# Graph network layers with pairwise distance-weighted aggregation over an adjacency matrix

A Trainium2 kernel in raw Bass, and a series of changes to it. Each change is traced through the code, then its result is given.

The 26 node tiles form seven column chunks, and the kernel streams the adjacency matrix through an eight-slot `ring` for three phases. The middle phase walks 98 pairs of a chunk A and a row tile J. For each pair the tensor engine forms distances and denominators in PSUM banks 4 and 5, the scalar, vector and gpsimd engines turn them into `hb`, and gpsimd and the vector engine multiply `hb` and its transpose by adjacency tiles for the aggregation matmuls. Every compute engine runs its own loop of turns, in which turn s handles several pairs at different stages. Only semaphores order the engines; the pair steps post one count per pair or per mirrored pair, and `HUSE` and `HB` assign banks 6 and 7 to the transposes of `hb` and of the moving rows in `rf`.

## The inputs

The reference program's inputs, by name, type and shape:

~~~text
x: float32 [3327, 64]
adj: float32 [3327, 3327]
L0_gnn_W: float32 [64, 128]
L1_gnn_weight: float32 [64, 64]
L1_gnn_bias: float32 [64]
L2_gnn_W: float32 [128, 64]
L2_gnn_b: float32 [64]
L3_gnn_weight: float32 [64, 64]
L3_gnn_bias: float32 [64]
~~~

## The kernel

This version passes the check below. Parts that the changes do not touch are left out, as marked.

~~~python
import concourse.bass as bass
from concourse import mybir
from contextlib import ExitStack
import numpy as np
P = 128
N = 3327
NT = (N + P - 1) // P
NPAD = NT * P
C = 64
CA = C + 1
CW = 4
W = CW * P
CHUNKS = [(t, min(CW, NT - t)) for t in range(0, NT, CW)]
NC = len(CHUNKS)
NQ = NT // 2
SPLIT = 3
MAX_NEIGH = 100
LN_EPS = 1e-5
MIN_NORM = 1e-15
TANH_CLIP = 1.0 - 1e-05
LN_FLOOR = 1e-18
OFF_ID, OFF_TRI = 0, P
(OFF_W0X, OFF_W0N, OFF_W2X, OFF_W2N, OFF_B1, OFF_B2, OFF_B3, OFF_W1, OFF_W3,
 NPAR) = (2 * P + i * C for i in range(10))
KG = C + 2
BP = 96
NBP = SPLIT * SPLIT
KR = BP + NBP
DVE_Q = (3, 7, 11)
POOL_Q = tuple(q for q in range(NQ) if q not in DVE_Q)
RING = 8
MK = 5
MR = 2 * MK
WR = 4
def adj_resnorm_program(nc, adjT, xin, xTin, params, out):
    f32, bf16 = mybir.dt.float32, mybir.dt.bfloat16
    u8, i16 = mybir.dt.uint8, mybir.dt.int16
    ALU, ACT, AX = mybir.AluOpType, mybir.ActivationFunctionType, mybir.AxisListType.X
    PAIRS = [(A, J, min(nt, J - I0 + 1), min(nt, J - I0)) for A, (I0, nt) in enumerate(CHUNKS) for J in range(I0, NT)]
    NP_ = len(PAIRS)
    FIRST = [min(k for k, p in enumerate(PAIRS) if p[0] == A) for A in range(NC)]
    LAST = [max(k for k, p in enumerate(PAIRS) if p[0] == A) for A in range(NC)]
    MIRRORS = [sum(1 for p in PAIRS[:k + 1] if p[3]) for k in range(NP_)]
    FLUSH = [(A, max(t, I0 + 1), min(t + CW, NT)) for A, (I0, _) in enumerate(CHUNKS) for t in range(I0, NT, CW)]
    FLUSH_AT = [max(k for k, p in enumerate(PAIRS) if p[0] == A and p[1] < hi) for A, lo, hi in FLUSH]
    FLUSH_OF = {(p[0], p[1]): min(f for f in range(len(FLUSH)) if FLUSH_AT[f] >= k) for k, p in enumerate(PAIRS)}
    SIDE = [(FLUSH_AT[f] + 6, 0, f) for f in range(len(FLUSH))]
    for A in range(NC):
        turns = (6, 7, 8, 10, 11, 12, 13) if A < NC - 3 else (6, 6, 7, 7, 7, 8, 9)
        SIDE += [(LAST[A] + turn, 1 + i, A) for i, turn in enumerate(turns)]
        if A + 1 < NC:
            SIDE += [(FIRST[A] + 1 + i, 8 + i, A + 1) for i in range(3)]
    SIDE.sort()
    LOOP = NP_ + 5
    def side_work(s, steps):
        for turn, step, c in SIDE:
            if step in steps and (turn == s or (s == LOOP - 1 and turn > s)):
                steps[step](c)
    LOADS = [("c", c, q) for c in range(NC) for q in range(NQ)]
    L1_BASE = len(LOADS)
    LOADS += [("p", k, 0) for k in range(NP_)]
    L2_BASE = len(LOADS)
    LOADS += [("c", c, q) for c in range(NC) for q in range(NQ)]
    ARRIVE, count = [], [0] * RING
    for n, (kind, k, _) in enumerate(LOADS):
        count[n % RING] += 32 if kind == "p" and PAIRS[k][3] else 16
        ARRIVE.append(count[n % RING])
    HUSE = [("m", 0)]
    for s in range(LOOP):
        if 0 <= s - 3 < NP_ and PAIRS[s - 3][3]:
            HUSE.append(("h", s - 3))
        side_work(s, {9: lambda A: HUSE.append(("m", A))})
    HB = {use: 6 + i % 2 for i, use in enumerate(HUSE)}
    ctx = ExitStack()
    with ctx:
        def sb(name, shape, dt=f32):
            return ctx.enter_context(nc.sbuf_tensor(name, shape, dt))
        def sem(name):
            return ctx.enter_context(nc.semaphore(name))
        def wait(eng, s, v):
            if v > 0:
                eng.wait_ge(s, v)
        par = sb("par", [P, NPAR])
        XA = sb("XA", [P, NT, CA])
        XB = sb("XB", [P, NT, CA])
        w8 = sb("w8", [P, NT, NPAD], u8)
# ... lines 87 to 90 left out
        scratch = sb("scratch", [P, 17, W])
        pb = sb("pb", [P, 2 * CW * C + 2 * CW * KR + CW * CA])
        parts = sb("parts", [P, SPLIT, NT], bf16)
        tri = sb("tri", [P, P], bf16)
# ... lines 95 to 100 left out
        PS = ctx.enter_context(nc.psum_tensor("PS", [P, 8, W], f32))
        ident = par[:, OFF_ID:OFF_ID + P]
        b_all = lambda off, nt: par[:, off:off + C].unsqueeze(1).to_broadcast([P, nt, C])
        deg, dcl, rdeg0, rdeg2, x2, Bv, coef, Bc, n2, nrm, mean, var, std, rstd, sdot, Av = (
            small[:, i, :] for i in range(16))
        factor = lambda J: gramM[BP:KR, J * P:J * P + P // 2].bitcast(bf16)
        factorX = lambda A, w: gramX[BP:KR, A % 2, 0:w // 2].bitcast(bf16)
        d2b = [scratch[:, i, :] for i in (0, 1, 15)]
        rb = [scratch[:, i, :] for i in (2, 3, 4, 16)]
        tb = d2b
        lpb = [scratch[:, i, :] for i in (5, 6)]
        lmb = [scratch[:, i, :] for i in (7, 8)]
        hb = [scratch[:, i, :] for i in (9, 10)]
        kdb = [scratch[:, i, :] for i in (11, 12)]
        ktb = [scratch[:, i, :] for i in (13, 14)]
# ... lines 116 to 119 left out
        WB = NT * P // 2
# ... lines 121 to 126 left out
        sq = pb[:, CW * C:2 * CW * C].rearrange("p (t c) -> p t c", c=C)
        rf = pb[:, 2 * CW * C:2 * CW * C + 2 * CW * KR].rearrange("p (t a c) -> p t a c", a=2, c=KR)
        pv = pb[:, 2 * CW * C + 2 * CW * KR:].rearrange("p (t c) -> p t c", c=CA)
        sqall = scratch[:, :, :].rearrange("p a w -> p (a w)")[:, 0:NT * C].rearrange("p (t c) -> p t c", c=C)
        s_par, s_x, s_xTin, s_out = sem("s_par"), sem("s_x"), sem("s_xTin"), sem("s_out")
# ... lines 132 to 136 left out
        S_ = {st: {n: sem(f"{n}{st}") for n in ("grp", "accT", "z", "var", "std", "feat", "x2", "fac", "new", "xT", "xTc",
# ... lines 138 to 145 left out
        def bc(ap, nt, c=C):
            return ap.unsqueeze(2).to_broadcast([P, nt, c])
        slot = lambda n: ring[:, n % RING, :]
        WACT = [I for I in range(NT) if I % 3 == 2]
        WDVE = [I for I in range(NT) if I % 3 != 2]
        G3 = CHUNKS
        def summed(g):
            c, q = divmod(g, NQ)
            if q in POOL_Q:
                return s_sump, c * (len(POOL_Q) - 1) + max(POOL_Q.index(q), 1)
            return s_sumd, c * len(DVE_Q) + DVE_Q.index(q) + 1
        @block.sync
        def _(sp):
            sp.dma_start(XA[:, :, 0:C], xin).then_inc(s_x, 16)
            sp.dma_start(par[:, :], params).then_inc(s_par, 16)
            for n, (kind, k, q) in enumerate(LOADS):
# ... lines 162 to 164 left out
                if m >= 0:
                    mk, mi, mq = LOADS[m]
                    if mk == "p":
                        wait(sp, s_kd, mi + 1)
                        wait(sp, s_kt, MIRRORS[mi])
                    elif m < L1_BASE:
                        wait(sp, s_mask, m + 1)
# ... lines 172 to 175 left out
                if kind == "c":
# ... lines 177 to 179 left out
                    src = adjT[J0 * P:(J0 + 2) * P, I0 * P:(I0 + nt) * P].rearrange("(j p) w -> p j w", p=P)
                    sp.dma_start(dst, src).then_inc(s_ld[n % RING], 16)
                else:
                    A, J, nb, nm = PAIRS[k]
# ... lines 184 to 186 left out
                    if nm:
                        dst = slot(n)[:, W:W + nm * P].rearrange("p (b f) -> p b f", f=P)
                        src = adjT[I0 * P:(I0 + nm) * P, J * P:(J + 1) * P].rearrange("(b p) f -> p b f", p=P)
                        sp.dma_start(dst, src).then_inc(s_ld[n % RING], 16)
            for g, (I0, nt) in enumerate(G3):
                wait(sp, s_o3, g + 1)
                sp.dma_start(out[:, I0:I0 + nt, :], XA[:, I0:I0 + nt, 0:C]).then_inc(s_out, 16)
            wait(sp, s_out, 16 * len(G3))
        def arrived(eng, n):
            wait(eng, s_ld[n % RING], ARRIVE[n])
        def tiles():
            for c in range(NC):
                for u in range(NT):
                    yield c * NT + u, c, u, NT - 1 - u
        @block.gpsimd
        def _(pool):
# ... lines 203 to 207 left out
            for c in range(NC):
# ... lines 209 to 214 left out
                for q in POOL_Q[1:]:
                    arrived(pool, c * NQ + q)
                    nc.gpsimd.tensor_tensor(sums, load(0) if q == 1 else sums, load(q), ALU.add).then_inc(s_sump, 1)
                    wait(pool, *summed(c * NQ + q))
            for s in range(NP_ + 3):
                k = s - 2
                if 0 <= k < NP_:
                    w = PAIRS[k][2] * P
                    wait(pool, s_l, k + 1)
                    nc.gpsimd.tensor_tensor(lpb[k % 2][:, 0:w], lpb[k % 2][:, 0:w], lmb[k % 2][:, 0:w],
                                       ALU.subtract).then_inc(s_L, 1)
                k = s - 3
                if 0 <= k < NP_:
                    w = PAIRS[k][2] * P
                    wait(pool, s_h, k + 1)
                    arrived(pool, L1_BASE + k)
                    wait(pool, s_agg, k - 1)
                    nc.gpsimd.tensor_tensor(kdb[k % 2][:, 0:w], hb[k % 2][:, 0:w], slot(L1_BASE + k)[:, 0:w],
                                       ALU.mult).then_inc(s_kd, 1)
        @block.vector
        def _(dve):
            chain = [0]
            def link(ins):
                chain[0] += 1
                ins.then_inc(s_dve, 1)
                dve.wait_ge(s_dve, chain[0])
            v = nc.vector
            def centre(y, lo, hi):
                link(v.reduce_sum(mean[:, lo:hi], y, AX))
                link(v.tensor_scalar(mean[:, lo:hi], mean[:, lo:hi], 1.0 / C, None, ALU.mult))
                return v.tensor_tensor(y, y, bc(mean[:, lo:hi], hi - lo), ALU.subtract)
            def norm_first(y, s, lo, hi, done):
                link(centre(y, lo, hi))
                link(v.tensor_tensor(s, y, y, ALU.mult))
                v.reduce_sum(var[:, lo:hi], s, AX).then_inc(done, 1)
            def norm_last(y, dst, lo, hi):
                link(v.reciprocal(rstd[:, lo:hi], std[:, lo:hi]))
                return v.tensor_tensor(dst, y, bc(rstd[:, lo:hi], hi - lo), ALU.mult)
            def column_sums(c):
                w = 2 * CHUNKS[c][1] * P
                wait(dve, s_sumd, (c + 1) * len(DVE_Q))
                wait(dve, s_sump, (c + 1) * (len(POOL_Q) - 1))
                v.tensor_tensor(sum_dve[c % 2][:, 0:w], sum_dve[c % 2][:, 0:w], sum_pool[c % 2][:, 0:w], ALU.add).then_inc(s_sum, 1)
            def post_b(st, c):
# ... lines 259 to 261 left out
                X = XA[:, I0:hi, 0:C]
# ... lines 263 to 287 left out
            def post_c(st, c):
                I0, nt = CHUNKS[c]
                hi = I0 + nt
                q = S_[st]
                y, s = yb[:, 0:nt, :], sq[:, 0:nt, :]
                new = XB[:, I0:hi, 0:C]
                wait(dve, q["std"], c + 1)
                norm_last(y, new, I0, hi).then_inc(q["feat"], 1)
            def factor_parts(c):
                I0, nt = CHUNKS[c]
                hi = I0 + nt
                B, r = Bv[:, I0:hi], Av[:, I0:hi]
                wait(dve, S_[0]["x2"], c + 1)
                link(v.tensor_scalar(B, x2[:, I0:hi], -1.0, 1.0, ALU.mult, ALU.add))
                link(v.tensor_copy(parts[:, 0, I0:hi], B))
# ... lines 303 to 310 left out
            def support(c):
                I0, nt = CHUNKS[c]
                wait(dve, S_[2]["sup"], c + 1)
                z = PS[:, 4, 0:nt * C].rearrange("p (t c) -> p t c", c=C)
                y, s = yb[:, 0:nt, :], sq[:, 0:nt, :]
                sc = float(2 ** (127 - MAX_NEIGH))
                link(v.tensor_scalar(y, z, sc, None, ALU.mult))
                link(v.tensor_copy(s3[:, I0:I0 + nt, 0, :], y))
                link(v.tensor_tensor(s, y, s3[:, I0:I0 + nt, 0, :], ALU.subtract))
                link(v.tensor_copy(s3[:, I0:I0 + nt, 1, :], s))
                v.tensor_tensor(s3[:, I0:I0 + nt, 2, :], s, s3[:, I0:I0 + nt, 1, :],
                                ALU.subtract).then_inc(s_x1, 1)
# ... lines 323 to 328 left out
            def hooks(st, c, q):
                if c < 0:
                    return
                if q == 3 and st == 0:
                    column_sums(c)
                if q == 6:
                    post_b(st, c)
                if q == 8:
                    post_c(st, c)
                if q == 10 and st == 0:
                    factor_parts(c)
                if q == 10 and st == 2:
                    support(c)
            def mask(g):
                if g >= NC * NQ:
                    return
                c, q = divmod(g, NQ)
                w = CHUNKS[c][1] * P
                arrived(dve, g)
                wait(dve, s_cnt, 2 * (g - MK) + 2)
                v.tensor_scalar(maskb[g % MK][:, :, 0:w],
                                slot(g).rearrange("p (j w) -> p j w", j=2)[:, :, 0:w],
                                0.0, None, ALU.not_equal).then_inc(s_mask, 1)
            NG = NC * NQ
            mask(0)
            for g in range(NG):
# ... lines 355 to 370 left out
                if q in DVE_Q:
                    sums = sum_dve[c % 2][:, 0:2 * w].rearrange("p (j w) -> p j w", j=2)
                    load = slot(g).rearrange("p (j w) -> p j w", j=2)[:, :, 0:w]
                    if q == DVE_Q[0]:
                        wait(dve, S_[0]["z"], c - 1)
                        v.tensor_copy(sums, load).then_inc(s_sumd, 1)
                    else:
                        wait(dve, s_sumd, summed(g)[1] - 1)
                        v.tensor_tensor(sums, sums, load, ALU.add).then_inc(s_sumd, 1)
# ... lines 380 to 382 left out
            wait(dve, S_[0]["new"], NC)
            link(v.tensor_scalar(dcl[:, :], deg[:, :], 1e-8, None, ALU.max))
            link(v.reciprocal(dcl[:, :], dcl[:, :]))
            link(v.tensor_scalar(coef[:, :], Bv[:, :], MIN_NORM, 0.5, ALU.max, ALU.mult))
            link(v.tensor_tensor(coef[:, :], coef[:, :], dcl[:, :], ALU.mult))
            v.tensor_tensor(Bc[:, :], Bv[:, :], coef[:, :], ALU.mult).then_inc(s_go1, 1)
            def gram_rows(A):
                I0, nt = CHUNKS[A]
                hi = I0 + nt
                wait(dve, s_mT, A)
                v.tensor_copy(rf[:, 0:nt, 1, 0:C], XB[:, I0:hi, 0:C])
                v.tensor_copy(rf[:, 0:nt, 1, C + 1:KG], x2[:, I0:hi].unsqueeze(2))
                rows = rf[:, 0:nt, 1, BP:KR].rearrange("p t (a b) -> p t a b", b=SPLIT)
                for i in range(SPLIT):
                    last = v.tensor_copy(rows[:, :, :, i], bc(parts[:, i, I0:hi], nt, SPLIT))
                last.then_inc(s_rf, 1)
            def flush(f):
                A, lo, hi = FLUSH[f]
                if lo >= hi:
                    return
                wait(dve, s_agg, FLUSH_AT[f] + 1)
                wait(dve, s_fl, f)
                src = PS[C:2 * C, 2 + f % 2, (lo % CW) * P:(lo % CW + hi - lo) * P]
                dst = mirror[C:2 * C, lo * P:hi * P]
                if A == 0:
                    v.tensor_copy(dst, src).then_inc(s_fl, 1)
                else:
                    v.tensor_tensor(dst, src, dst, ALU.add).then_inc(s_fl, 1)
            def aggregate(A):
                lo, nt = CHUNKS[A]
                hi = lo + nt
                X = XB[:, lo:hi, 0:C]
                rows = PS[:, A % 2, 0:nt * P].rearrange("p (t a c) -> p t a c", a=2, c=C)
                V, U = pv[:, 0:nt, 0:C], pv[:, 0:nt, C:CA]
# ... lines 417 to 421 left out
                link(v.tensor_reduce(pv[:, 0:nt, 0:1], pv[:, 0:nt, 1:C], AX, ALU.add, negate=True))
                link(v.tensor_tensor(p1, V, X, ALU.mult))
                link(v.reduce_sum(sdot[:, lo:hi], p1, AX))
                link(v.scalar_tensor_tensor(Av[:, lo:hi].unsqueeze(2), sdot[:, lo:hi].unsqueeze(2), -2.0, U, ALU.mult, ALU.add))
                link(v.tensor_tensor(Av[:, lo:hi], Av[:, lo:hi], coef[:, lo:hi], ALU.mult))
                link(v.tensor_tensor(p1, X, bc(Av[:, lo:hi], nt), ALU.mult))
                link(v.tensor_tensor(p2, V, bc(Bc[:, lo:hi], nt), ALU.mult))
                v.tensor_tensor(p2, p2, p1, ALU.subtract).then_inc(s_pagg, 1)
            def tangent(A):
                lo, nt = CHUNKS[A]
                hi = lo + nt
                z = PS[:, A % 2, 0:nt * C].rearrange("p (t c) -> p t c", c=C)
                wait(dve, s_pz, A + 1)
                link(v.tensor_tensor(XA[:, lo:hi, 0:C], z, b_all(OFF_B1, nt), ALU.add))
                link(v.tensor_tensor(yb[:, 0:nt, :], XA[:, lo:hi, 0:C], XA[:, lo:hi, 0:C], ALU.mult))
                link(v.reduce_sum(n2[:, lo:hi], yb[:, 0:nt, :], AX))
                v.memset(sdot[:, lo:hi], 0.0).then_inc(s_pzr, 1)
            steps = {0: flush, 3: aggregate, 7: tangent, 8: gram_rows}
            gram_rows(0)
            for s in range(LOOP):
                k = s - 1
                if 0 <= k < NP_:
                    w = PAIRS[k][2] * P
                    wait(dve, s_r, k + 1)
                    v.tensor_tensor(tb[k % 3][:, 0:w], d2b[k % 3][:, 0:w], rb[k % 4][:, 0:w], ALU.mult).then_inc(s_t, 1)
                    wait(dve, s_t, k + 1)
                    v.tensor_scalar(tb[k % 3][:, 0:w], tb[k % 3][:, 0:w], TANH_CLIP, None, ALU.min).then_inc(s_a, 1)
                k = s
                if k < NP_:
                    w = PAIRS[k][2] * P
                    wait(dve, s_D, k + 1)
                    wait(dve, s_relu, k + 1)
                    wait(dve, s_h, k - 3)
                    v.scalar_tensor_tensor(rb[k % 4][:, 0:w], PS[:, 4 + k % 2, 0:w], MIN_NORM, d2b[k % 3][:, 0:w],
                                           ALU.max, ALU.mult).then_inc(s_v, 1)
                k = s - 3
                if 0 <= k < NP_:
                    w = PAIRS[k][2] * P
                    wait(dve, s_L, k + 1)
                    wait(dve, s_kd, k - 1)
                    wait(dve, s_hT, MIRRORS[k - 2] if k >= 2 else 0)
                    v.tensor_tensor(hb[k % 2][:, 0:w], lpb[k % 2][:, 0:w], rb[k % 4][:, 0:w], ALU.mult).then_inc(s_h, 1)
                k = s - 4
                if 0 <= k < NP_ and PAIRS[k][3]:
                    wm = PAIRS[k][3] * P
                    wait(dve, s_hT, MIRRORS[k])
                    arrived(dve, L1_BASE + k)
                    wait(dve, s_agg, k - 1)
                    v.tensor_tensor(ktb[k % 2][:, 0:wm], PS[:, HB[("h", k)], 0:wm],
                                    slot(L1_BASE + k)[:, W:W + wm], ALU.mult).then_inc(s_kt, 1)
                side_work(s, steps)
            Y = XA[:, :, 0:C]
            wait(dve, s_nrm, 1)
            v.tensor_scalar(nrm[:, :], nrm[:, :], MIN_NORM, None, ALU.max).then_inc(s_v1, 1)
            wait(dve, s_v1, 1)
            link(v.reciprocal(Av[:, :], nrm[:, :]))
            wait(dve, s_th, 1)
            link(v.tensor_tensor(Av[:, :], Av[:, :], sdot[:, :], ALU.mult))
            link(v.tensor_tensor(Y, Y, bc(Av[:, :], NT), ALU.mult))
            link(v.tensor_tensor(Y, Y, XB[:, :, 0:C], ALU.add))
            norm_first(Y, sqall, 0, NT, s_v1)
            wait(dve, s_sd1, 1)
            norm_last(Y, Y, 0, NT).then_inc(s_x1, 1)
            done_w = [0]
            def widen(I):
                wait(dve, s_l3, I - WR + 1)
                v.tensor_scalar(wide[I % WR], w8[:, :, I * P:(I + 1) * P], float(P), None,
                                ALU.mult).then_inc(s_wdv, 1)
            for I in WDVE:
                if I < WR:
# ... lines 492 to 496 left out
            for g, (I0, nt) in enumerate(G3):
                hi = I0 + nt
                while todo and todo[0] < hi + WR:
                    widen(todo.pop(0))
                y, s = yb[:, 0:nt, :], sq[:, 0:nt, :]
# ... lines 502 to 507 left out
                wait(dve, s_y3, g + 1)
                link(v.tensor_tensor(y, y, XB[:, I0:hi, 0:C], ALU.add))
                link(v.tensor_tensor(y, y, b_all(OFF_B3, nt), ALU.add))
                centre(y, I0, hi).then_inc(s_v3, 1)
# ... lines 512 to 514 left out
        def _(act):
            a = nc.scalar
            def copy_accT(st, c):
                nt = CHUNKS[c][1]
                wait(act, S_[st]["grp"], (c + 1) * NQ)
                wait(act, S_[st]["z"], c)
                a.copy(accT[:, 0:nt * P], PS[:, c % 2, 0:nt * P]).then_inc(S_[st]["accT"], 1)
            def deviation(lo, hi, ready, n, done):
                wait(act, ready, n)
                a.activation(std[:, lo:hi], var[:, lo:hi], ACT.Sqrt, bias=cst[:, 0:1], scale=1.0 / C).then_inc(done, 1)
            act_chain = [0]
            def link(ins):
                act_chain[0] += 1
                ins.then_inc(s_act, 1)
                act.wait_ge(s_act, act_chain[0])
            def squares(y, dst, lo, hi, done=None):
                for i in range(hi - lo):
                    last = a.activation(sq[:, i, :], y[:, i, :], ACT.Square, accum_out=dst[:, lo + i:lo + i + 1])
                if done is None:
                    link(last)
                else:
                    last.then_inc(done, 1)
            def norm_std(st, c):
                I0, nt = CHUNKS[c]
                if st == 2:
                    wait(act, s_n2, c + 1)
                    a.activation(nrm[:, I0:I0 + nt], n2[:, I0:I0 + nt], ACT.Sqrt).then_inc(s_nrm, 1)
                wait(act, S_[st]["var"], c + 1)
                squares(yb, var, I0, I0 + nt)
                deviation(I0, I0 + nt, S_[st]["var"], c + 1, S_[st]["std"])
            def features(c):
                I0, nt = CHUNKS[c]
                hi = I0 + nt
                wait(act, S_[0]["feat"], c + 1)
                squares(XB[:, I0:hi, 0:C], x2, I0, hi, S_[0]["x2"])
                wait(act, S_[0]["x2"], c + 1)
                wait(act, S_[0]["xT"], c)
                a.activation(XB[:, I0:hi, C:CA], x2[:, I0:hi].unsqueeze(2), ACT.Identity, bias=1.0)
                a.copy(rf[:, 0:nt, 0, C:C + 1], x2[:, I0:hi].unsqueeze(2))
                a.mul(rf[:, 0:nt, 0, 0:C], XB[:, I0:hi, 0:C], -2.0).then_inc(S_[0]["new"], 1)
            def copy_xT(st, c):
                I0, nt = CHUNKS[c]
                wait(act, S_[st]["xT"], c + 1)
                rows = KG if st == 0 else C
                if st == 0:
                    for i in range(nt):
                        a.copy(factor(I0 + i), PS[BP:KR, 7, i * P:(i + 1) * P])
                a.copy(gramM[0:rows, I0 * P:(I0 + nt) * P], PS[0:rows, 7, 0:nt * P]).then_inc(S_[st]["xTc"], 1)
            def hooks(st, c, u):
                if c < 0:
                    return
                if u == 3:
                    copy_accT(st, c)
                if u == 15:
                    norm_std(st, c)
                if u == 18 and st == 0:
                    features(c)
                if u == 22:
                    copy_xT(st, c)
            wait(act, s_cst, 2)
            for t, c, u, J in tiles():
                I0, nt = CHUNKS[c]
                wait(act, s_cnt, t + 1)
                a.activation(w8[:, J, I0 * P:(I0 + nt) * P], PS[:, 2 + t % 3, 0:nt * P], ACT.Relu,
                             bias=cst[:, 2:3]).then_inc(s_w8, 1)
                hooks(0, c - 1, u)
            for u in range(NT):
                hooks(0, NC - 1, u)
            def moving_copy(A):
                nt = CHUNKS[A][1]
                wait(act, s_mT, A + 1)
                wait(act, s_D, FIRST[A - 1] if A >= 2 else 0)
                bank = HB[("m", A)]
                a.copy(gramX[0:KG, A % 2, 0:nt * P], PS[0:KG, bank, 0:nt * P])
                a.copy(factorX(A, nt * P), PS[BP:KR, bank, 0:nt * P]).then_inc(s_mc, 1)
            def acc_copy(A):
                lo, nt = CHUNKS[A]
                wait(act, s_agg, LAST[A] + 1)
                a.copy(mirror[0:C, lo * P:(lo + nt) * P], PS[0:C, A % 2, 0:nt * P]).then_inc(s_pacc, 1)
            def agg_copy(A):
                lo, nt = CHUNKS[A]
                wait(act, s_pT, A + 1)
                a.copy(mirror[0:C, lo * P:(lo + nt) * P], PS[0:C, A % 2, 0:nt * P]).then_inc(s_pTc, 1)
            steps = {1: acc_copy, 5: agg_copy, 10: moving_copy}
            a.preload_act_table_set("natural_log_exp_and_others")
            moving_copy(0)
            for s in range(LOOP):
                k = s
                if k < NP_:
                    w = PAIRS[k][2] * P
                    wait(act, s_d2, k + 1)
                    wait(act, s_l, k - 2)
                    a.activation(d2b[k % 3][:, 0:w], PS[:, 4 + k % 2, 0:w], ACT.Relu).then_inc(s_relu, 1)
                k = s - 2
                if 0 <= k < NP_:
                    w = PAIRS[k][2] * P
                    wait(act, s_a, k + 1)
                    wait(act, s_h, k - 1)
                    a.activation(lpb[k % 2][:, 0:w], tb[k % 3][:, 0:w], ACT.Ln, bias=1.0)
                    a.activation(lmb[k % 2][:, 0:w], tb[k % 3][:, 0:w], ACT.Ln, bias=1.0, scale=-1.0).then_inc(s_l, 1)
                k = s
                if k < NP_:
                    w = PAIRS[k][2] * P
                    wait(act, s_v, k + 1)
                    a.activation(rb[k % 4][:, 0:w], rb[k % 4][:, 0:w], ACT.Ln, bias=cst[:, 1:2]).then_inc(s_lv, 1)
                    wait(act, s_lv, k + 1)
                    a.activation(rb[k % 4][:, 0:w], rb[k % 4][:, 0:w], ACT.Exp, scale=-0.5).then_inc(s_r, 1)
                side_work(s, steps)
            wait(act, s_pzr, NC)
            a.activation(nrm[:, :], n2[:, :], ACT.Sqrt).then_inc(s_nrm, 1)
            wait(act, s_v1, 1)
            a.activation(sdot[:, :], nrm[:, :], ACT.Tanh).then_inc(s_th, 1)
            deviation(0, NT, s_v1, 2, s_sd1)
            def widen(I):
                wait(act, s_l3, I - WR + 1)
                a.activation(wide[I % WR], w8[:, :, I * P:(I + 1) * P], ACT.Copy, scale=float(P)).then_inc(s_wac, 1)
            wait(act, s_x1, 1)
            for I in WACT:
                if I < WR:
                    widen(I)
            for c in range(NC):
                I0, nt = CHUNKS[c]
                wait(act, s_xT2, c + 1)
                a.copy(gramM[0:C, I0 * P:(I0 + nt) * P], PS[0:C, 7, 0:nt * P]).then_inc(s_xT2c, 1)
            for c in range(NC):
                for u in range(NT):
                    hooks(2, c, u)
            todo = [I for I in WACT if I >= WR]
            for g, (I0, nt) in enumerate(G3):
                while todo and todo[0] < I0 + nt + WR:
                    widen(todo.pop(0))
                wait(act, s_v3, g + 1)
                squares(yb, var, I0, I0 + nt)
                deviation(I0, I0 + nt, s_v3, g + 1, s_sd3)
        @block.tensor
        def _(pe):
            T = nc.tensor
            def project(st, c):
                I0, nt = CHUNKS[c]
                WX, WN = (OFF_W0X, OFF_W0N) if st == 0 else (OFF_W2X, OFF_W2N)
# ... lines 655 to 674 left out
            def x_transposes(st, c):
                I0, nt = CHUNKS[c]
                wait(pe, S_[st]["new" if st == 0 else "feat"], c + 1)
                if st == 0:
                    wait(pe, S_[0]["fac"], c + 1)
                wait(pe, S_[st]["xTc"], c)
                for i in range(nt):
                    src = rf[:, i, 0, :] if st == 0 else XB[:, I0 + i, 0:C]
                    rows = KR if st == 0 else C
                    last = T.transpose(PS[0:rows, 7, i * P:(i + 1) * P], src, ident)
                last.then_inc(S_[st]["xT"], 1)
            def supports(c):
                I0, nt = CHUNKS[c]
                wait(pe, S_[2]["xTc"], c + 1)
                wait(pe, s_x1, 1 + c)
                for i in range(nt):
                    t = I0 + i
                    last = T.matmul(PS[:, 4, i * C:(i + 1) * C], gramM[0:C, t * P:(t + 1) * P],
                                    par[0:C, OFF_W3:OFF_W3 + C], start=True, stop=True)
                last.then_inc(S_[2]["sup"], 1)
            def hooks(st, c, q):
                if c < 0:
                    return
                if q == 4:
                    project(st, c)
                if q == 10:
                    x_transposes(st, c)
                if q == 11 and st == 2:
                    supports(c)
            def stream(st, base):
                sems = S_[st]
                for g in range(NC * NQ):
                    c, q = divmod(g, NQ)
                    w = CHUNKS[c][1] * P
                    J0 = NT - 2 - 2 * q
                    arrived(pe, base + g)
                    if q == 0:
                        wait(pe, sems["accT"], c - 1)
                    for half, jj in ((0, 1), (1, 0)):
                        last = T.matmul(PS[half * C:(half + 1) * C, c % 2, 0:w], XA[:, J0 + jj, 0:C],
                                        slot(base + g)[:, jj * W:jj * W + w], start=(q == 0), stop=(q == NQ - 1),
                                        skip_group_check=True)
                    last.then_inc(sems["grp"], 1)
                    for u in (2 * q, 2 * q + 1) if st == 0 else ():
                        t, jj = c * NT + u, 1 - u % 2
                        bank = PS[:, 2 + t % 3, 0:w]
                        wait(pe, s_mask, g + 1)
                        wait(pe, s_w8, t - 2)
                        last = T.matmul(bank, tri[:, :], maskb[g % MK][:, jj, 0:w], start=True, stop=(u == 0))
                        if u == 1:
                            last = T.matmul(bank, neg[:, :], maskb[g % MK][:, 1, 0:w], start=False, stop=True)
                        elif u > 1:
                            wait(pe, s_run, g if u % 2 == 0 else g + 1)
                            last = T.matmul(bank, neg[:, :], runb[t % MR][:, 0:w], start=False, stop=True)
                        last.then_inc(s_cnt, 1)
                    if st == 2 and g % 2 == 1 and g // 2 < NC:
                        own_transposes(g // 2)
                    hooks(st, c - 1, q)
                for q in range(NQ):
                    hooks(st, NC - 1, q)
            def own_transposes(c):
                I0, nt = CHUNKS[c]
                wait(pe, s_xT2c, c)
                for i in range(nt):
                    last = T.transpose(PS[0:C, 7, i * P:(i + 1) * P], XA[:, I0 + i, 0:C], ident)
                last.then_inc(s_xT2, 1)
            wait(pe, s_par, 16)
# ... lines 742 to 744 left out
            def moving_transposes(A):
                nt = CHUNKS[A][1]
                wait(pe, s_rf, A + 1)
                release(("m", A))
                for i in range(nt):
                    last = T.transpose(PS[0:KR, HB[("m", A)], i * P:(i + 1) * P], rf[:, i, 1, :], ident)
                last.then_inc(s_mT, 1)
            def release(use):
                n = HUSE.index(use)
                if n >= 2:
                    kind, i = HUSE[n - 2]
                    if kind == "m":
                        wait(pe, s_mc, i + 1)
                    else:
                        wait(pe, s_kt, MIRRORS[i])
            def distances(k):
                A, J, nb, _ = PAIRS[k]
                w = nb * P
                wait(pe, s_mc, A + 1)
                wait(pe, s_v, k - 1)
                T.matmul(PS[:, 4 + k % 2, 0:w], gramM[0:KG, J * P:(J + 1) * P], gramX[0:KG, A % 2, 0:w],
                         start=True, stop=False, skip_group_check=True).then_inc(s_d2, 1)
            def denominators(k):
                A, J, nb, _ = PAIRS[k]
                w = nb * P
                wait(pe, s_relu, k + 1)
                T.matmul(PS[:, 4 + k % 2, 0:w], factor(J), factorX(A, w), start=False, stop=True,
                         skip_group_check=True).then_inc(s_D, 1)
            def sum_rows(A):
                lo, nt = CHUNKS[A]
                wait(pe, s_pacc, A + 1)
                wait(pe, s_fl, max(f for f in range(len(FLUSH)) if FLUSH[f][0] <= A and FLUSH[f][1] < lo + nt) + 1)
                for i in range(nt):
                    last = T.transpose(PS[:, A % 2, i * P:(i + 1) * P], mirror[:, (lo + i) * P:(lo + i + 1) * P], ident)
                last.then_inc(s_prow, 1)
            def agg_transposes(A):
                wait(pe, s_pagg, A + 1)
                for i in range(CHUNKS[A][1]):
                    last = T.transpose(PS[0:C, A % 2, i * P:(i + 1) * P], sq[:, i, :], ident)
                last.then_inc(s_pT, 1)
            def agg_project(A):
                lo, nt = CHUNKS[A]
                wait(pe, s_pTc, A + 1)
                for i in range(nt):
                    last = T.matmul(PS[:, A % 2, i * C:(i + 1) * C], mirror[0:C, (lo + i) * P:(lo + i + 1) * P],
                                    par[0:C, OFF_W1:OFF_W1 + C], start=True, stop=True)
                last.then_inc(s_pz, 1)
            steps = {2: sum_rows, 4: agg_transposes, 6: agg_project, 9: moving_transposes}
            wait(pe, S_[0]["xTc"], NC)
            wait(pe, s_w8, NC * NT)
            wait(pe, s_go1, 1)
            moving_transposes(0)
            distances(0)
            for s in range(LOOP):
                if s < NP_:
                    denominators(s)
                if s + 1 < NP_:
                    distances(s + 1)
                k = s - 5
                if 0 <= k < NP_:
                    A, J, nb, nm = PAIRS[k]
                    I0 = CHUNKS[A][0]
                    f = FLUSH_OF[(A, J)]
                    if k == FIRST[A]:
                        wait(pe, s_pzr, A - 1)
                    wait(pe, s_kd, k + 1)
                    if nm:
                        wait(pe, s_kt, MIRRORS[k])
                        wait(pe, s_fl, f - 1)
                    for i in range(nb):
                        last = T.matmul(PS[0:C, A % 2, i * P:(i + 1) * P], XB[:, J, 1:CA], kdb[k % 2][:, i * P:(i + 1) * P],
                                        start=(k == FIRST[A] and i == 0), stop=(J == NT - 1), skip_group_check=True)
                        if i < nm:
                            last = T.matmul(PS[C:2 * C, 2 + f % 2, (J % CW) * P:(J % CW + 1) * P], XB[:, I0 + i, 1:CA],
                                            ktb[k % 2][:, i * P:(i + 1) * P], start=(J == FLUSH[f][1] and i == 0),
                                            stop=(i == nm - 1), skip_group_check=True)
                    last.then_inc(s_agg, 1)
                k = s - 3
                if 0 <= k < NP_:
                    wait(pe, s_h, k + 1)
                    if PAIRS[k][3]:
                        release(("h", k))
                        for i in range(PAIRS[k][3]):
                            last = T.transpose(PS[:, HB[("h", k)], i * P:(i + 1) * P], hb[k % 2][:, i * P:(i + 1) * P], ident)
                        last.then_inc(s_hT, 1)
                side_work(s, steps)
            wait(pe, s_x1, 1)
            stream(2, L2_BASE)
            wait(pe, s_x1, 1 + NC)
            for I in range(NT):
                if I in WACT:
                    wait(pe, s_wac, WACT.index(I) + 1)
                else:
                    wait(pe, s_wdv, WDVE.index(I) + 1)
                b = (I // 2) % 4
                if I % CW == 0:
                    wait(pe, s_y3, I // CW - 1)
                for J in range(NT):
                    o = (I % 2) * SPLIT * C
                    last = T.matmul(PS[:, b, o:o + SPLIT * C], widebf[I % WR][:, J, :],
                                    s3[:, J, :, :].rearrange("p s c -> p (s c)"),
                                    start=(J == 0 and I % 2 == 0), stop=(J == NT - 1), skip_group_check=True)
                last.then_inc(s_l3, 1)
_INPUTS = ("adjT", "xin", "xT", "params")
def kernel(x, adj, L0_gnn_W, L1_gnn_weight, L1_gnn_bias, L2_gnn_W, L2_gnn_b, L3_gnn_weight, L3_gnn_bias):
# ... lines 850 to 865 left out
    args = [nc.dram_tensor(n, arrays[n].shape, mybir.dt.float32, kind="ExternalInput").ap() for n in _INPUTS]
    out = nc.dram_tensor("out", (P, NT, C), mybir.dt.float32, kind="ExternalOutput").ap()
# ... lines 868 to 872 left out
~~~

## The check

Each version is built for the chip and then run in the instruction-level simulator with its race detector on. The run must end, and the outputs must be finite and agree with the reference within bounds. A version can fail by a data race (a PSUM bank conflict among them), a semaphore race, a deadlock, NaN or inf, wrong values, a read of memory that it has not written, or a refusal by the build. The simulator fills memory that was never written with NaN and refuses most reads of bytes that still belong to an earlier tile.

## Change 1, to the kernel above

~~~diff
--- before.py
+++ after.py
@@ -67,8 +67,8 @@
         ARRIVE.append(count[n % RING])
     HUSE = [("m", 0)]
     for s in range(LOOP):
-        if 0 <= s - 3 < NP_ and PAIRS[s - 3][3]:
-            HUSE.append(("h", s - 3))
+        if 0 <= s - 4 < NP_ and PAIRS[s - 4][3]:
+            HUSE.append(("h", s - 4))
         side_work(s, {9: lambda A: HUSE.append(("m", A))})
     HB = {use: 6 + i % 2 for i, use in enumerate(HUSE)}
     ctx = ExitStack()
@@ -819,7 +819,7 @@
                                             ktb[k % 2][:, i * P:(i + 1) * P], start=(J == FLUSH[f][1] and i == 0),
                                             stop=(i == nm - 1), skip_group_check=True)
                     last.then_inc(s_agg, 1)
-                k = s - 3
+                k = s - 4
                 if 0 <= k < NP_:
                     wait(pe, s_h, k + 1)
                     if PAIRS[k][3]:
~~~

The tensor engine's transposes of `hb` for pair k move from turn k + 3 to turn k + 4, and the `HUSE` list is built with the same offset. Two things are to be checked: whether `HUSE` lists the uses of the two `HB` banks in the order in which the tensor engine issues them, and whether `hb[k % 2]` is transposed before the vector engine overwrites it.

Per turn s, `HUSE` appends `("h", s - 4)` for a mirrored pair and then any `("m", A)` of step 9. In the tensor loop the block under `k = s - 4` stands before `side_work(s, steps)`, whose step 9 is `moving_transposes`. List and issue order agree, so `HUSE[n - 2]` in `release` is the bank's previous user, and its reader's count (`s_mc` or `s_kt`) is awaited. `LOOP` is 103, so turn 101 still reaches pair 97.

`hb[k % 2]` is next written for pair k + 2, whose `wait(dve, s_hT, MIRRORS[k - 2] if k >= 2 else 0)` asks for pair k's `MIRRORS[k]`. The last transpose of a pair carries that count, and the Trainium skill's page "TensorE: Matmul & The Clock Gate" has matmuls complete in program order, so the reads are over. `s_kd` covers gpsimd's read likewise.

`ktb` for pair k waits in vector turn k + 4 for tensor turn k + 4. The pair steps there need `s_relu` k + 5, `s_v` k + 4, `s_kd` k, `s_kt` `MIRRORS[k - 1]` and `s_h` k + 1, all posted without that `ktb`; `s_mc`, `s_fl`, `s_pzr` and `release` ask for earlier work.

Verdict: it passes the check.

Result: the version passed the check.

## Change 2, on top of change 1

~~~diff
--- before.py
+++ after.py
@@ -796,8 +796,6 @@
             moving_transposes(0)
             distances(0)
             for s in range(LOOP):
-                if s < NP_:
-                    denominators(s)
                 if s + 1 < NP_:
                     distances(s + 1)
                 k = s - 5
@@ -819,7 +817,7 @@
                                             ktb[k % 2][:, i * P:(i + 1) * P], start=(J == FLUSH[f][1] and i == 0),
                                             stop=(i == nm - 1), skip_group_check=True)
                     last.then_inc(s_agg, 1)
-                k = s - 4
+                k = s - 3
                 if 0 <= k < NP_:
                     wait(pe, s_h, k + 1)
                     if PAIRS[k][3]:
@@ -827,6 +825,8 @@
                         for i in range(PAIRS[k][3]):
                             last = T.transpose(PS[:, HB[("h", k)], i * P:(i + 1) * P], hb[k % 2][:, i * P:(i + 1) * P], ident)
                         last.then_inc(s_hT, 1)
+                if s < NP_:
+                    denominators(s)
                 side_work(s, steps)
             wait(pe, s_x1, 1)
             stream(2, L2_BASE)
~~~

The tensor engine's transposes of `hb` return to turn k + 3 while `HUSE` keeps its offset of 4, and `denominators(s)` moves behind them. Two things are to be checked: whether each bank that `release` frees follows the order in `HUSE`, and whether the `s_h` count awaited before `denominators(s)` can be reached without the `s_D` count that this call posts.

`HUSE` lists `("h", s - 4)` before turn s's `("m", A)`, while the tensor engine now issues pair s - 3 there. At turn 28 the list reads h24, m2, h25 and the engine issues h25, m2. `HB` alternates 6 and 7, so m2 and h25 use different banks. One bank still sees h23 then m2, the other h24 then h25, and `release` awaits the right reader.

In turn s the vector engine issues the `rb` product for pair s behind `wait(dve, s_D, k + 1)`, and only then `hb` for pair s - 3, which posts `s_h`. Tensor turns 0 to 2 have issued three denominators, so `s_D` is 3. In tensor turn 3, `wait(pe, s_h, k + 1)` runs with k = 0 and needs 1. It stands outside `if PAIRS[k][3]:`, so pair 0 is not exempt. `denominators(3)`, the fourth `s_D` count, is behind that wait. The vector engine needs `s_D` 4 before the `hb` that makes `s_h` 1. Neither moves.

`release(("h", 25))` would close a like circle at turn 28 through `s_kt`, but turn 3 comes first.

Verdict: it deadlocks.

Result: the version deadlocked.

~~~text
DeadlockException: Deadlock detected!
simulate(): machine quiescent with 9 timeline(s) still parked — deadlock:
  Core 0: DVE waits for PE, PE waits for DVE.
  Core 0: DVE is stuck at I-2974 (EventSemaphore, just before kernel.py:455): q_D (Sem150) is 3 and must be >= 4. PE I-8507 (Matmult, kernel.py:771) would add 1, but comes 1 instruction after I-8506, where PE is stuck; 94 more instructions would add to it.
  Core 0: PE is stuck at I-8506 (EventSemaphore, just before kernel.py:771): q_h (Sem157) is 0 and must be >= 1. DVE I-2977 (TensorTensor, kernel.py:463) would add 1, but comes 2 instructions after I-2974, where DVE is stuck; 97 more instructions would add to it.
[cut]
~~~

## Change 3, on top of change 1

~~~diff
--- before.py
+++ after.py
@@ -438,7 +438,7 @@
                 v.memset(sdot[:, lo:hi], 0.0).then_inc(s_pzr, 1)
             steps = {0: flush, 3: aggregate, 7: tangent, 8: gram_rows}
             gram_rows(0)
-            for s in range(LOOP):
+            for s in range(-1, LOOP):
                 k = s - 1
                 if 0 <= k < NP_:
                     w = PAIRS[k][2] * P
@@ -446,7 +446,14 @@
                     v.tensor_tensor(tb[k % 3][:, 0:w], d2b[k % 3][:, 0:w], rb[k % 4][:, 0:w], ALU.mult).then_inc(s_t, 1)
                     wait(dve, s_t, k + 1)
                     v.tensor_scalar(tb[k % 3][:, 0:w], tb[k % 3][:, 0:w], TANH_CLIP, None, ALU.min).then_inc(s_a, 1)
-                k = s
+                k = s - 3
+                if 0 <= k < NP_:
+                    w = PAIRS[k][2] * P
+                    wait(dve, s_L, k + 1)
+                    wait(dve, s_kd, k - 1)
+                    wait(dve, s_hT, MIRRORS[k - 2] if k >= 2 else 0)
+                    v.tensor_tensor(hb[k % 2][:, 0:w], lpb[k % 2][:, 0:w], rb[k % 4][:, 0:w], ALU.mult).then_inc(s_h, 1)
+                k = s + 1
                 if k < NP_:
                     w = PAIRS[k][2] * P
                     wait(dve, s_D, k + 1)
@@ -454,13 +461,6 @@
                     wait(dve, s_h, k - 3)
                     v.scalar_tensor_tensor(rb[k % 4][:, 0:w], PS[:, 4 + k % 2, 0:w], MIN_NORM, d2b[k % 3][:, 0:w],
                                            ALU.max, ALU.mult).then_inc(s_v, 1)
-                k = s - 3
-                if 0 <= k < NP_:
-                    w = PAIRS[k][2] * P
-                    wait(dve, s_L, k + 1)
-                    wait(dve, s_kd, k - 1)
-                    wait(dve, s_hT, MIRRORS[k - 2] if k >= 2 else 0)
-                    v.tensor_tensor(hb[k % 2][:, 0:w], lpb[k % 2][:, 0:w], rb[k % 4][:, 0:w], ALU.mult).then_inc(s_h, 1)
                 k = s - 4
                 if 0 <= k < NP_ and PAIRS[k][3]:
                     wm = PAIRS[k][3] * P
@@ -598,13 +598,7 @@
             steps = {1: acc_copy, 5: agg_copy, 10: moving_copy}
             a.preload_act_table_set("natural_log_exp_and_others")
             moving_copy(0)
-            for s in range(LOOP):
-                k = s
-                if k < NP_:
-                    w = PAIRS[k][2] * P
-                    wait(act, s_d2, k + 1)
-                    wait(act, s_l, k - 2)
-                    a.activation(d2b[k % 3][:, 0:w], PS[:, 4 + k % 2, 0:w], ACT.Relu).then_inc(s_relu, 1)
+            for s in range(-1, LOOP):
                 k = s - 2
                 if 0 <= k < NP_:
                     w = PAIRS[k][2] * P
@@ -612,8 +606,14 @@
                     wait(act, s_h, k - 1)
                     a.activation(lpb[k % 2][:, 0:w], tb[k % 3][:, 0:w], ACT.Ln, bias=1.0)
                     a.activation(lmb[k % 2][:, 0:w], tb[k % 3][:, 0:w], ACT.Ln, bias=1.0, scale=-1.0).then_inc(s_l, 1)
+                k = s + 1
+                if k < NP_:
+                    w = PAIRS[k][2] * P
+                    wait(act, s_d2, k + 1)
+                    wait(act, s_l, k - 2)
+                    a.activation(d2b[k % 3][:, 0:w], PS[:, 4 + k % 2, 0:w], ACT.Relu).then_inc(s_relu, 1)
                 k = s
-                if k < NP_:
+                if 0 <= k < NP_:
                     w = PAIRS[k][2] * P
                     wait(act, s_v, k + 1)
                     a.activation(rb[k % 4][:, 0:w], rb[k % 4][:, 0:w], ACT.Ln, bias=cst[:, 1:2]).then_inc(s_lv, 1)
@@ -795,11 +795,7 @@
             wait(pe, s_go1, 1)
             moving_transposes(0)
             distances(0)
-            for s in range(LOOP):
-                if s < NP_:
-                    denominators(s)
-                if s + 1 < NP_:
-                    distances(s + 1)
+            for s in range(-1, LOOP):
                 k = s - 5
                 if 0 <= k < NP_:
                     A, J, nb, nm = PAIRS[k]
@@ -827,6 +823,10 @@
                         for i in range(PAIRS[k][3]):
                             last = T.transpose(PS[:, HB[("h", k)], i * P:(i + 1) * P], hb[k % 2][:, i * P:(i + 1) * P], ident)
                         last.then_inc(s_hT, 1)
+                if s + 1 < NP_:
+                    denominators(s + 1)
+                if s + 2 < NP_:
+                    distances(s + 2)
                 side_work(s, steps)
             wait(pe, s_x1, 1)
             stream(2, L2_BASE)
~~~

The pair loops on the tensor, vector and scalar engines start at turn -1, with distances, Relu, denominators and the `s_v` product one turn earlier and some steps reordered. Two things are to be checked: whether `rb[k % 4]` is read into `hb` before the product for pair k + 4 overwrites it, and whether the waits on `s_relu`, `s_D`, `s_v` and `s_h` form no cycle.

`rb[k % 4]` is last read by the `hb` product of pair k, in vector turn k + 3. The product for pair k + 4 overwrites it in that same turn, under `k = s + 1`, printed after the `hb` block. Its `wait(dve, s_h, k - 3)` comes to k + 1 there, the count that pair k's `hb` instruction carries. The Trainium skill's page "PSUM — Partial Sum Buffer" says that an increment attached to an engine instruction fires on completion, so the read is over.

In scalar turn s, Ln takes `s_a` and `s_h`, Relu for s + 1 takes `s_d2`, and the Ln on `rb` that Exp follows takes `s_v`, all from turn s - 1; Relu's `s_l` is from the Ln just before it. In tensor turn s, `s_kd`, `s_kt`, `s_h` and `s_v` trace back to vector turn s - 1 or earlier, while `denominators(s + 1)` needs `s_relu` of scalar turn s. Vector turn s needs `s_relu`, `s_D` and `s_hT` of turn s, and its own `hb` for `s_h`.

Within a turn the pair steps' waits run scalar, tensor, vector and never back; gpsimd's counts serve later turns, and side work follows the pair steps. `distances(0)`, before the loop, starts turn -1.

Verdict: it passes the check.

Result: the version passed the check.
